# A change to a kernel

A Trainium2 kernel in raw Bass. Each change is traced through the code before it is run; then its result is given, and at the end why.

## The inputs

The reference program's inputs, by name, type and shape:

~~~text
L0_attn_x: float32 [8, 1024, 128]
L0_attn_qkv_w: float32 [128, 384]
L0_attn_qkv_b: float32 [384]
L0_attn_gate_w: float32 [128, 128]
L0_attn_gate_b: float32 [128]
L0_attn_ln_g: float32 [128]
L0_attn_ln_b: float32 [128]
L0_ffn_router_w: float32 [8, 128]
L0_ffn_router_b: float32 [8]
L0_ffn_temperature: float32 [1]
L0_ffn_wg: float32 [8, 128, 256]
L0_ffn_wp: float32 [8, 128, 256]
L0_ffn_wo: float32 [8, 256, 128]
~~~

## The kernel

This version passes the check below. Parts that the changes do not touch are left out, as marked.

~~~python
from contextlib import ExitStack
import concourse.bass as bass
from concourse import mybir
F32 = mybir.dt.float32
F32R = mybir.dt.float32r
BF16 = mybir.dt.bfloat16
I32 = mybir.dt.int32
U32 = mybir.dt.uint32
ALU = mybir.AluOpType
ACT = mybir.ActivationFunctionType
AX_X = mybir.AxisListType.X
LN_EPS = 1e-5
DEN_EPS = 1e-6
GATE_EPS = 1e-8
SINKHORN_ITERS = 3
TEMP_MIN = 0.1
BIG = 4.0
def sparse_block_kernel(nc, x, qkv_w, qkv_b, gate_w, gate_b, ln_g, ln_b,
                        router_w, router_b, temperature, wg, wp, wo, out):
    P = nc.NUM_PARTITIONS
    B, T, D = x.shape
    E, _, FF = wg.shape
    C = T // P
    NT = B * C
    G = 4
    GW = G * P
    NG = NT // G
    GB = C // G
    D1 = D + 1
    FB = FF // P
    NTOK = NT * P
    K = E - 1
    K2 = 2 * K
    W = 2 * P
    NBLOCK = NT // 2 + K - 1
    PAIRS = (NT - K + 1) // 2
    SINGLES = NT + K - 1 - 2 * PAIRS
    NE = PAIRS + SINGLES
    NB = 10
    AHEAD = 2
    LEAD = 6
    SOON = 52
    PACK = 8
    NPACK = -(-NE // PACK)
    BASE, Z = slice(0, D), slice(D, 2 * D)
    GATE_UP, TOKEN, GATE_LOW, SLOT_UP = range(2 * D, 2 * D + 4)
    ROW_UP, ROW = 2 * D + 2, 2 * D + 4
    NOWHERE = 2 * NBLOCK * W
    LV, V1 = E + D1, slice(E, E + D1)
    HIGH, LOW, DOWN = slice(0, 2 * FF), slice(2 * FF, 4 * FF), slice(4 * FF, 4 * FF + FB * D)
    W_EXPERT = DOWN.stop
    assert D == P and C == 8 and GB == 2 and FB == 2 and K * NT <= 512
    x_view = x.rearrange("b (c p) d -> b p c d", p=P)
    out_rows = out.rearrange("b t d -> (b t) d")
    by_lower = nc.dram_tensor("by_lower", ((NBLOCK + 1) * W, ROW), F32).ap()
    by_upper = nc.dram_tensor("by_upper", ((NBLOCK + 1) * W, ROW_UP), F32).ap()
    FIRST_PASS = [*range(LEAD), *range(PAIRS, NE), *range(LEAD, PAIRS)]
    def listed(n):
        return FIRST_PASS[n] if n < NE else n - NE
    def width(n):
        return 1 + (listed(n) < PAIRS)
    def tiles_before(n):
        return sum(width(m) for m in range(n))
    def pairs_before(n):
        return sum(width(m) == 2 for m in range(n))
    def gone_after(n):
        return 16 * sum(width(m) for m in range(n % NB, n + 1, NB))
    with ExitStack() as ctx:
        def sb(name, shape, dt=F32):
            return ctx.enter_context(nc.sbuf_tensor(name, shape, dt))
        def sem(name):
            return ctx.enter_context(nc.semaphore(name))
        def steps(names):
            return [sem(name) for name in names.split()]
        rows = sb("rows", [P, NT, ROW])
        with ExitStack() as late:
            def last_use(name, shape, dt=F32):
                return late.enter_context(nc.sbuf_tensor(name, shape, dt))
            with nc.sbuf_tensor("w_plain", [P, 2, 4 * FF], F32) as w_plain:
                pass
            w_now = last_use("w_now", [P, 2, 4 * FF], F32R)
            row = last_use("row", [P, NB, 2, ROW])
            with nc.sbuf_tensor("xT_plain", [P, 2, W], F32) as xT_plain:
                pass
            xT_high = last_use("xT_high", [P, 2, W], F32R)
        with nc.sbuf_tensor("z_split", [P, NT, P], F32R) as z_split:
            pass
        zT = sb("zT", [P, NT, P])
        ident = sb("ident", [P, P])
        ones = sb("ones", [P, P])
        causal = sb("causal", [P, P])
        minus = sb("minus", [P, P])
        blank = sb("blank", [P, ROW])
        with nc.sbuf_tensor("w_high", [P, 4 * D], F32R) as w_high:
            pass
        w_raw = sb("w_raw", [P, 4 * D])
        w_in = sb("w_in", [P, 4 * D])
        with nc.sbuf_tensor("w_low", [P, 4 * D], F32R) as w_low:
            pass
        w_sum = sb("w_sum", [P, 4 * D])
        bias_row = sb("bias_row", [P, 4 * D])
        g_col = sb("g_col", [P, 1])
        b_col = sb("b_col", [P, 1])
        b_wide = sb("b_wide", [P, P])
        rw_raw = sb("rw_raw", [E, D])
        rw_turned = sb("rw_turned", [P, E])
        rw_centred = sb("rw_centred", [P, E])
        rb = sb("rb", [P, E])
        rbt = sb("rbt", [P, E])
        temp = sb("temp", [P, 1])
        temp_c = sb("temp_c", [P, 1])
# ... lines 112 to 158 left out
        lead_late = sb("lead_late", [1, LEAD])
        lead_need = sb("lead_need", [1, LEAD], I32)
        pair_sum = sb("pair_sum", [K2, 1], I32)
        pair_no = sb("pair_no", [K2, 1], I32)
        pairs_f = sb("pairs_f", [K2, 1])
        single_f = sb("single_f", [K2, 1])
        bounds = sb("bounds", [1, 3, 2, K + 1])
        len_s = sb("len_s", [1, 2, K])
        blocks_before = sb("blocks_before", [1, 2, K + 1])
        len_b = sb("len_b", [1, 2, K])
        single_from = sb("single_from", [1, 2, K + 1])
        pair_end = sb("pair_end", [1, K])
        pair_len = sb("pair_len", [1, K - 1])
        row_tile = sb("row_tile", [1, 2, NE], I32)
        before_class = sb("before_class", [K2, K2])
        ones_h = sb("ones_h", [P, P], BF16)
        tile_h = sb("tile_h", [K2, P], BF16)
        before_h = sb("before_h", [P, P], BF16)
        cls = sb("cls", [P, 2, NT])
        member = sb("member", [P, 2, K, NT], BF16)
        placed = sb("placed", [P, 2, NT, K])
        tile_sum = sb("tile_sum", [NT, K2], BF16)
        class_sum = sb("class_sum", [K2, 1], I32)
        class_tiles = sb("class_tiles", [K2, 1], I32)
        class_tilesf = sb("class_tilesf", [K2, 1])
        class_before = sb("class_before", [K2, K2], BF16)
        slot = sb("slot", [P, 2, NT])
        slot_u = sb("slot_u", [P, NT], U32)
        on_placed = placed[0:1].rearrange("o a t k -> o (a t k)")
        in_later = on_placed[:, 0:2 * NE * (K - 1)].rearrange("o (a n k) -> o a n k", a=2, k=K - 1)
        single_later = on_placed[:, 500:500 + 2 * SINGLES * (K + 1)].rearrange("o (a n k) -> o a n k", a=2, k=K + 1)
        single_part = on_placed[:, 700:700 + 2 * SINGLES * (K - 1)].rearrange("o (a n k) -> o a n k", a=2, k=K - 1)
        pair_part = rB[0:1].rearrange("o t e -> o (t e)")[:, 0:2 * NE * (K - 1)]\
            .rearrange("o (a n k) -> o a n k", a=2, k=K - 1)
        assert 500 >= 2 * NE * (K - 1) and 700 >= 500 + 2 * SINGLES * (K + 1) and 2 * K * NT >= 700 + 2 * SINGLES * (K - 1)
        spare = rA[0:1].rearrange("o t e -> o (t e)")
        entry_cls = spare[:, 0:2 * NPACK * PACK].rearrange("o (a n) -> o a n", a=2)
        shifted = spare[:, 2 * NPACK * PACK:4 * NPACK * PACK].rearrange("o (r k) -> o r k", k=PACK)
        pair_sum_s = spare[:, 200:200 + 2 * NE].rearrange("o (a n) -> o a n", a=2)
        tile_f = spare[:, 300:300 + 2 * NE].rearrange("o (a n) -> o a n", a=2)
        single_cls, single_tile, change = (
            spare[:, at:at + 2 * SINGLES].rearrange("o (a n) -> o a n", a=2) for at in (400, 430, 460))
        assert 4 * NPACK * PACK <= 200 and 2 * NE <= 100 and 2 * SINGLES <= 30
        powers = sb("powers", [1, PACK])
        packed = sb("packed", [1, 2 * NPACK])
        packed_no = sb("packed_no", [1, 2 * NPACK], I32)
        need = sb("need", [1, PAIRS])
        need_first = sb("need_first", [1, PAIRS])
        need_no = sb("need_no", [1, PAIRS], I32)
        with ExitStack() as early:
            def first(name, shape, dt=F32):
                return early.enter_context(nc.sbuf_tensor(name, shape, dt))
            th = first("th", [P, GW])
            kg = first("kg", [P, GW])
            ek = first("ek", [P, GW])
            rk = first("rk", [P, GW])
            eq = first("eq", [P, GW])
            kp = first("kp", [P, 2, G, P])
            qp = first("qp", [P, 2, G, P])
            ktok = first("ktok", [P, G, P])
            scores = first("scores", [P, 2, G, P])
            state = first("state", [P, C, D1])
            den = first("den", [P, G])
            rden = first("rden", [P, G])
        xT_low = sb("xT_low", [P, 2, W], F32R)
        relu = sb("relu", [P, 2, FB * W])
        hT = sb("hT", [P, 3, FB, W])
# ... lines 226 to 233 stand in the diff
            "stat_step var_ready sqrt_out scale_ready z_act z_dve z_pool zT_ready zT_act zT_dve base_done")
        lv_ready = [sem(f"lv_ready{g}") for g in range(NG)]
        (v_biased, w_lv_ready, lv_act, lv_dve) = steps("v_biased w_lv_ready lv_act lv_dve")
        ew_loaded = [sem(f"ew_loaded{e}") for e in range(E)]
        (route_dve, route_act, route_pe) = steps("route_dve route_act route_pe")
        (projections_rounded, projections_divided, z_rounded, z_divided) = steps(
            "projections_rounded projections_divided z_rounded z_divided")
        (g_ready, k_ready, q_ready, th_done, kg_done, ek_done, eq_done, kp_done, qp_done) = steps(
            "g_ready k_ready q_ready th_done kg_done ek_done eq_done kp_done qp_done")
        (a_ready, a_masked, kt_ready, kt_saved, s_ready, s_saved, o_ready, den_step, row_done,
         o_half, half_step, o_chunk, chunk_step) = steps(
            "a_ready a_masked kt_ready kt_saved s_ready s_saved o_ready den_step row_done "
            "o_half half_step o_chunk chunk_step")
        (whole_loaded, w_rounded, w_divided, class_counted, pack_ready, gate_step, gates_summed, gates_inverted) = steps(
            "whole_loaded w_rounded w_divided class_counted pack_ready gate_step gates_summed gates_inverted")
        row_in = [sem(f"row_in{q}") for q in range(NB)]
        row_out = [sem(f"row_out{q}") for q in range(NB)]
        (row_turned, xT_rounded, xT_ready, w_copied, g_up, u_up, relu_done, h_done, wo_done,
         y_saved, landed) = steps(
            "row_turned xT_rounded xT_ready w_copied g_up u_up relu_done h_done wo_done y_saved landed")
        WQ, WK, WG, WV = (slice(i * D, (i + 1) * D) for i in range(4))
        REST = slice(0, 3 * D)
        EARLY = 3
        SPLIT = EARLY + 2
        NCONST = 10 + 4 + 6 + 1
        FREED_BY = [((e + 1) * W_EXPERT - E * W_EXPERT + NT * LV - 1) // (G * LV) for e in range(E)]
        SPLIT_AFTER = {3: 0, 4: 1, 6: 2, 8: 3, 10: 4, 13: 5}
        assert all(n > FREED_BY[e] for n, e in SPLIT_AFTER.items()) and FREED_BY[E - 1] == NG - 1
        BLOCKS = [(0, C), (C, 2 * C)] + [(t0, t0 + 2 * C) for t0 in range(2 * C, NT, 2 * C)]
        block_of = {t // G: k for k, block in enumerate(BLOCKS) for t in range(*block)}
        ACT_Z, DVE_Z, POOL_Z = (0, 1, 3, 5, 8, 11, 13), (6, 14), (2, 4, 7, 9, 10, 12, 15)
        ACT_ZT, DVE_ZT = (0, 1, 2, 3, 4, 6, 7, 8, 9, 14, 13, 12), (5, 11, 10, 15)
        ACT_LV, DVE_LV = (0, 1, 2, 3, 5, 7, 8, 9, 10, 13, 12, 14, 15), (4, 6, 11)
        TURN_ORDER = (0, 1, 2, 3, 4, 5, 6, 7, 8, 9, 11, 10, 14, 13, 12, 15)
        TURN_BANKS = ((0, 3, 6, 9, 14, 15), (1, 4, 7, 11, 13), (2, 5, 8, 10, 12))
        LV_BANKS = ((0, 2, 4, 6, 8, 11, 13, 14), (1, 3, 5, 7, 9, 10, 12, 15))
        turn_bank = {g: 4 + at for at, line in enumerate(TURN_BANKS) for g in line}
        lv_bank = {g: 2 * at for at, line in enumerate(LV_BANKS) for g in line}
        turned_before = {g: line[i] for line in TURN_BANKS for i, g in enumerate(line[1:])}
        lv_before = {g: line[i] for line in LV_BANKS for i, g in enumerate(line[1:])}
        assert all(sorted(sum(lines, ())) == list(range(NG)) for lines in (
            (ACT_Z, DVE_Z, POOL_Z), (ACT_ZT, DVE_ZT), (ACT_LV, DVE_LV), TURN_BANKS, LV_BANKS))
        SHIFTED, TOKEN_MAX, DIAG, COL_SHIFTED = 14, 15, 19, 20
        ROUND = 5
        def col_summed(s):
            return COL_SHIFTED + ROUND * s + 1
        RANKED_STEP = col_summed(SINKHORN_ITERS - 1) + 14
        MEMBER_STEP = RANKED_STEP + 4
        TILE_SUM_STEP = MEMBER_STEP + 1
        CLASS_STEP = TILE_SUM_STEP + 4
        PLACED_STEP = CLASS_STEP + 2
        SLOTS_STEP = PLACED_STEP + 3
        WIDE_STEP = SLOTS_STEP + 9
        TABLES_STEP = WIDE_STEP + 43
        ROUTE_BANK = 2
        COUNT = slice(K * NT, K * NT + K2)
        SOON_COUNT = slice(K * NT + K2, K * NT + K2 + 1)
        WIDE = slice(464, 464 + 6 * (K + 1))
        LAST_BANKS = (6, 7, 3, 4)
        PLACES = [(0, ROUTE_BANK), (1, 4)]
        def group(n, of=zT):
            return of[:, n * G:(n + 1) * G, :].rearrange("p g t -> p (g t)")
        def z_high(n):
            return group(n % 2, z_split)
        def z_low(n):
            return group(n, z_split)
        def bank_q(n):
            return 1 if n <= EARLY else 2
        PE_COL_MAX, PE_COL_SPREAD, PE_COL_SUM = 1, 2, 3
        PE_COUNTS = PE_COL_SUM + SINKHORN_ITERS
        PE_CLASSES = PE_COUNTS + 1
        PE_SLOTS = PE_CLASSES + 1
        PE_WIDE = PE_SLOTS + 1
        def states_before(n):
            return (C - 1) * (n // GB) + G * (n % GB)
        def turn_of(n):
            return n // NB + 1
        def pack_reader(engine):
            packs = {}
            def expert(a, i):
                at = listed(a * NE + i)
                k = a * NPACK + at // PACK
                if k not in packs:
                    _, (packs[k],) = nc.values_load_multi_w_load_instructions(
                        packed_no[:, k:k + 1], engines=[engine], min_val=0, max_val=E ** PACK - 1, bass_reorder=False,
                        skip_runtime_bounds_check_because="eight class numbers below 8 in base 8")
                return (packs[k] >> (3 * (at % PACK))) & (E - 1)
            return expert
        block = ctx.enter_context(nc.Block())
        @block.sync
        def _(sp):
            for b in range(B):
                sp.dma_start(rows[:, b * C:(b + 1) * C, BASE], x_view[b]).then_inc(x_in[b], 16)
            def load_expert(e):
                sp.dma_start(w_expert[:, e, LOW][:, 0:FF], wg[e]).then_inc(ew_loaded[e], 16)
                sp.dma_start(w_expert[:, e, LOW][:, FF:2 * FF], wp[e]).then_inc(ew_loaded[e], 16)
                sp.dma_start(w_expert[:, e, DOWN].rearrange("p (b d) -> p b d", b=FB),
                             wo[e].rearrange("(b p) d -> p b d", p=P)).then_inc(ew_loaded[e], 16)
            load_expert(0)
            sp.wait_ge(const_ready, NCONST)
            sp.dma_start(by_lower.rearrange("(n p) r -> p n r", p=P),
                         blank[:].unsqueeze(1).to_broadcast([P, 2 * (NBLOCK + 1), ROW])).then_inc(lower_cleared, 16)
            sp.dma_start(by_upper.rearrange("(n p) r -> p n r", p=P),
                         blank[:, 0:ROW_UP].unsqueeze(1).to_broadcast([P, 2 * (NBLOCK + 1), ROW_UP])).then_inc(upper_cleared, 16)
            def load_row(n, source, columns):
                q, tiles = n % NB, width(n)
                if n >= NB:
                    sp.wait_ge(row_out[q], gone_after(n - NB))
                first = sp.value_load(row_tile[:, n // NE, listed(n):listed(n) + 1], min_val=0, max_val=2 * NBLOCK)
# ... lines 343 to 351 stand in the diff
                    sp.wait_ge(landed, NE)
                sp.dma_start(row[:, q, 0:tiles, 0:columns],
                             source.rearrange("(t p) r -> p t r", p=P)[:, bass.ds(first, tiles), :]).then_inc(row_in[q], 16)
            for e in range(1, E - 1):
                sp.wait_ge(o_ready, FREED_BY[e] + 1)
                load_expert(e)
            sp.wait_ge(route_dve, TABLES_STEP)
            for n in range(LEAD):
                load_row(n, by_lower, ROW)
            sp.wait_ge(o_chunk, G)
            sp.dma_start(w_whole[:, :, 0:FF], wg.rearrange("e p f -> p e f")).then_inc(whole_loaded, 16)
            sp.dma_start(w_whole[:, :, FF:2 * FF], wp.rearrange("e p f -> p e f")).then_inc(whole_loaded, 16)
            for n in range(LEAD, NE):
                if n == LEAD + 4:
                    load_expert(E - 1)
                load_row(n, by_lower, ROW)
            for n in range(NE, 2 * NE):
                load_row(n, by_upper, ROW_UP)
        @block.gpsimd
        def _(pool):
            pool.memset(ones[:], 1.0).then_inc(const_ready, 1)
            pool.memset(ident[:], 0.0).then_inc(const_ready, 1)
            pool.memset(minus[:], -1.0 / P).then_inc(const_ready, 1)
            pool.memset(minus_one[:], -1.0).then_inc(const_ready, 1)
            pool.memset(causal[:], 1.0).then_inc(const_ready, 1)
            pool.memset(ones_h[:], 1.0).then_inc(const_ready, 1)
            pool.memset(tile_h[:], float(W)).then_inc(const_ready, 1)
            pool.memset(before_h[:], 1.0).then_inc(const_ready, 1)
            pool.memset(before_class[:], 1.0).then_inc(const_ready, 1)
            def count_up(target, pattern, base, per_partition=0):
                return pool.iota(target, pattern=pattern, base=base, channel_multiplier=per_partition,
                                 allow_small_or_imprecise_dtypes=True).then_inc(const_ready, 1)
            count_up(rank[:], [[-1, E]], E)
            count_up(class_no[:], [[1, K]], 0)
            count_up(rows[:, :, TOKEN].bitcast(U32), [[P, NT]], 0, 1)
            pool.memset(blank[:], 0.0).then_inc(const_ready, 1)
            pool.memset(lv[:, :, LV - 1], 1.0).then_inc(const_ready, 1)
            pool.wait_ge(const_ready, NCONST - 7)
            pool.affine_select(out=ident[:], in_=ident[:], compare_op=ALU.not_equal, fill=1.0, base=0,
                               pattern=[[-1, P]], channel_multiplier=1).then_inc(const_ready, 1)
            pool.affine_select(out=causal[:], in_=causal[:], compare_op=ALU.is_ge, fill=0.0, base=0,
                               pattern=[[1, P]], channel_multiplier=-1).then_inc(const_ready, 1)
            pool.affine_select(out=before_h[:], in_=before_h[:], compare_op=ALU.is_ge, fill=0.0, base=-1,
                               pattern=[[1, P]], channel_multiplier=-1).then_inc(const_ready, 1)
            pool.affine_select(out=before_class[:], in_=before_class[:], compare_op=ALU.is_ge, fill=0.0, base=-1,
                               pattern=[[1, K2]], channel_multiplier=-1).then_inc(const_ready, 1)
            count_up(blank[:, TOKEN:TOKEN + 1].bitcast(U32), [[1, 1]], NOWHERE)
            count_up(blank[:, SLOT_UP:SLOT_UP + 1].bitcast(U32), [[1, 1]], NOWHERE)
            pool.wait_ge(const_ready, NCONST - 1)
            pool.memset(before_class[0:K, K:K2], 0.0).then_inc(const_ready, 1)
            pool.wait_ge(v_loaded, 16 * 4)
            pool.wait_ge(const_ready, NCONST)
            pool.tensor_scalar(b_wide[:], ones[:], b_col[:], 1.0 / P, ALU.mult, ALU.mult)
            pool.tensor_scalar(w_in[:, WV], w_raw[:, WV], g_col[:], None, ALU.mult).then_inc(w_scaled, 1)
            pool.tensor_scalar(bias_row[:, WV], bias_row[:, WV], 1.0 / P, None, ALU.mult).then_inc(w_step, 1)
            pool.wait_ge(w_scaled, 1)
            pool.wait_ge(w_step, 1)
            pool.tensor_tensor(bias_row[:, WV], bias_row[:, WV], w_in[:, WV], ALU.add).then_inc(v_biased, 1)
            def normalise(g):
                pool.wait_ge(scale_ready, block_of[g] + 1)
                for t in range(g * G, (g + 1) * G):
                    last = pool.tensor_scalar(rows[:, t, Z], rows[:, t, BASE], rs[:, 1, t:t + 1], z_off[:, t:t + 1],
                                              ALU.mult, ALU.add)
                last.then_inc(z_pool, 1)
            normalise(2)
            pool.wait_ge(w_loaded, 16 * 4)
            pool.tensor_scalar(w_in[:, REST], w_raw[:, REST], g_col[:], None, ALU.mult).then_inc(w_scaled, 1)
            pool.tensor_scalar(bias_row[:, REST], bias_row[:, REST], 1.0 / P, None, ALU.mult).then_inc(w_step, 1)
            normalise(4)
            normalise(7)
            pool.wait_ge(w_sum_saved, 1)
            pool.wait_ge(w_step, 2)
            pool.tensor_tensor(w_sum[:, REST], w_sum[:, REST], bias_row[:, REST], ALU.add).then_inc(w_step, 1)
            pool.wait_ge(w_step, 3)
            pool.tensor_tensor(w_in[:, REST], w_in[:, REST], w_sum[:, REST], ALU.add).then_inc(w_step, 1)
            pool.wait_ge(w_step, 4)
            pool.tensor_scalar(w_in[:, WK], w_in[:, WK], 0.5, None, ALU.mult).then_inc(w_step, 1)
            pool.tensor_scalar(w_in[:, WQ], w_in[:, WQ], 1.0 / P, None, ALU.add).then_inc(w_step, 1)
            normalise(9)
            normalise(10)
            normalise(12)
            normalise(15)
            for k in range(PACK):
                pool.memset(powers[:, k:k + 1], float(E ** k)).then_inc(pack_ready, 1)
            def table(target, pattern, base):
                pool.iota(target, pattern=pattern, base=base, channel_multiplier=0,
                          allow_small_or_imprecise_dtypes=True).then_inc(pack_ready, 1)
            table(pair_at[:, 0:PAIRS], [[1, PAIRS]], 0)
            table(pair_at[:, PAIRS:NE], [[1, SINGLES // 2], [0, 2]], PAIRS)
            table(tile_at[:, 0:PAIRS], [[2, PAIRS]], 0)
            table(tile_at[:, PAIRS:NE], [[1, SINGLES]], 2 * PAIRS)
            pool.memset(before_wide[:], 1.0).then_inc(pack_ready, 1)
            pool.wait_ge(pack_ready, PACK + 5)
            for a in range(2):
                pool.affine_select(out=before_wide[:, a], in_=before_wide[:, a], compare_op=ALU.is_ge, fill=0.0,
                                   base=a * K - 1, pattern=[[1, K + 1]], channel_multiplier=-1).then_inc(pack_ready, 1)
            pool.wait_ge(pack_ready, PACK + 7)
            pool.memset(before_wide[0:K, 1], 0.0).then_inc(pack_ready, 1)
            pool.wait_ge(scale_ready, len(BLOCKS) + 1)
            pool.wait_ge(z_act, len(ACT_Z))
            pool.wait_ge(z_dve, len(DVE_Z))
            pool.wait_ge(z_pool, len(POOL_Z))
            for n in range(NG):
                for t in range(n * G, (n + 1) * G):
                    last = pool.tensor_scalar(rows[:, t, BASE], rows[:, t, BASE], r1p[:, t:t + 1],
                                              base_off[:, t:t + 1], ALU.mult, ALU.add)
                last.then_inc(base_done, 1)
            gates_done = [0]
            def gate(ins):
                gates_done[0] += 1
                ins.then_inc(gate_step, 1)
                pool.wait_ge(gate_step, gates_done[0])
            pool.wait_ge(route_dve, RANKED_STEP)
            gate(pool.tensor_tensor(rC[:, :, 0:4], rC[:, :, 0:4], rC[:, :, 4:8], ALU.add))
            gate(pool.tensor_tensor(rC[:, :, 0:2], rC[:, :, 0:2], rC[:, :, 2:4], ALU.add))
            pool.tensor_tensor(first_low, is_low, top1, ALU.mult)
            pool.tensor_tensor(second_low, is_low, top2, ALU.mult)
            gate(pool.tensor_tensor(gate_scale, rC[:, :, 0], rC[:, :, 1], ALU.add))
            gate(pool.tensor_scalar(gate_scale, gate_scale, GATE_EPS, GATE_EPS, ALU.add, ALU.mult))
            gate(pool.tensor_tensor(gate_scale, gate_scale, top1, ALU.add))
            pool.tensor_tensor(gate_scale, gate_scale, top2, ALU.add).then_inc(gates_summed, 1)
            pool.tensor_tensor(top2, top2, second_low, ALU.subtract)
            gate(pool.tensor_tensor(top1, top1, first_low, ALU.subtract))
            gate(pool.tensor_tensor(first_low, first_low, top2, ALU.add))
            pool.wait_ge(gates_inverted, 1)
            gate(pool.tensor_tensor(gate_scale, gate_scale, root2[:], ALU.mult))
            pool.tensor_tensor(second_low, second_low, top1, ALU.add)
            gate(pool.tensor_tensor(gate_scale, gate_scale, root2[:], ALU.mult))
            pool.tensor_tensor(rows[:, :, GATE_LOW], first_low, gate_scale, ALU.mult)
            gate(pool.tensor_tensor(rows[:, :, GATE_UP], second_low, gate_scale, ALU.mult))
            pool.wait_ge(lower_cleared, 16)
# ... lines 483 to 497 stand in the diff
                for k in range(width(n)):
                    pool.wait_ge(y_saved, tiles_before(n) + k + 1)
                    pool.indirect_dma_start(by_upper, bass.IndirectOffsetOnAxis(
                        ap=row[:, q, k, SLOT_UP:SLOT_UP + 1].bitcast(U32), axis=0),
                        row[:, q, k, 0:ROW_UP], None, bounds_check=NBLOCK * W - 1, oob_is_err=False)\
                        .then_inc(row_out[q], 16)
                if n >= AHEAD:
                    pool.wait_ge(row_out[(n - AHEAD) % NB], gone_after(n - AHEAD))
                    pool.sem_inc(landed, 1)
            for n in range(NE - AHEAD, NE):
                pool.wait_ge(row_out[n % NB], gone_after(n))
                pool.sem_inc(landed, 1)
            for n in range(NE, 2 * NE):
                q = n % NB
                for k in range(width(n)):
                    pool.wait_ge(y_saved, tiles_before(n) + k + 1)
                    pool.indirect_dma_start(out_rows, bass.IndirectOffsetOnAxis(
                        ap=row[:, q, k, TOKEN:TOKEN + 1].bitcast(U32), axis=0),
                        row[:, q, k, BASE], None, bounds_check=NTOK - 1, oob_is_err=False)\
                        .then_inc(row_out[q], 16)
            for n in range(2 * NE - NB, 2 * NE):
                pool.wait_ge(row_out[n % NB], gone_after(n))
        @block.scalar
        def _(act):
            act.dma_start(rw_raw[:], router_w).then_inc(rw_loaded, 16)
            act.dma_start(rb[:], router_b.partition_broadcast(P)).then_inc(rw_loaded, 16)
            act.dma_start(temp[:], temperature.partition_broadcast(P)).then_inc(rw_loaded, 16)
            act.dma_start(g_col[:], ln_g.rearrange("(p a) -> p a", a=1)).then_inc(v_loaded, 16)
            act.dma_start(b_col[:], ln_b.rearrange("(p a) -> p a", a=1)).then_inc(v_loaded, 16)
            act.dma_start(w_raw[:, WV], qkv_w[:, 2 * D:3 * D]).then_inc(v_loaded, 16)
            act.dma_start(bias_row[:, WV], qkv_b[2 * D:3 * D].partition_broadcast(P)).then_inc(v_loaded, 16)
            def save_zT(g):
                act.wait_ge(zT_ready, TURN_ORDER.index(g) + 1)
                act.activation(zT[:, g * G:(g + 1) * G, :], psum[:, turn_bank[g], :].rearrange("p (g t) -> p g t", g=G),
                               ACT.Identity, bias=ones[:, 0:1]).then_inc(zT_act, 1)
            def root(k):
                t0, t1 = BLOCKS[k]
                act.wait_ge(var_ready, k + 1)
                act.activation(sq[:, :, t0:t1], va[:, :, t0:t1], ACT.Sqrt).then_inc(sqrt_out, 1)
            act.wait_ge(const_ready, NCONST)
            act.activation(rden[:, 0:1], ones[:, 0:1], ACT.Sqrt)
            def normalise(g):
                act.wait_ge(scale_ready, block_of[g] + 1)
                for t in range(g * G, (g + 1) * G):
                    last = act.activation(rows[:, t, Z], rows[:, t, BASE], ACT.Identity,
                                          bias=z_off[:, t:t + 1], scale=rs[:, 1, t:t + 1])
                last.then_inc(z_act, 1)
            def save_lv(g):
                act.wait_ge(lv_ready[g], 1)
                act.activation(lv[:, g * G:(g + 1) * G, 0:E + D].rearrange("p (b k) x -> p b k x", b=2),
                               psum[:, lv_bank[g]:lv_bank[g] + 2, 0:2 * (E + D)].rearrange("p b (k x) -> p b k x", k=2),
                               ACT.Copy).then_inc(lv_act, 1)
            root(0)
            act.dma_start(w_raw[:, 0:2 * D], qkv_w[:, 0:2 * D]).then_inc(w_loaded, 16)
            act.dma_start(w_raw[:, WG], gate_w).then_inc(w_loaded, 16)
            normalise(0)
            act.dma_start(bias_row[:, 0:2 * D], qkv_b[0:2 * D].partition_broadcast(P)).then_inc(w_loaded, 16)
            act.dma_start(bias_row[:, WG], gate_b.partition_broadcast(P)).then_inc(w_loaded, 16)
            normalise(1)
            root(1)
            save_zT(0)
            save_zT(1)
            normalise(3)
            save_lv(0)
            root(2)
# ... lines 563 to 737 left out
        def _(dve):
# ... lines 739 to 743 left out
                def link(ins):
                    step(ins)
                    dve.wait_ge(signal, count[0])
# ... lines 747 to 1045 left out
                link(dve.tensor_scalar(pair_sum[:], class_sum[:], -float(P), None, ALU.add))
                link(dve.tensor_scalar(pair_no[:], pair_sum[:], W.bit_length() - 1, None, ALU.arith_shift_right))
                link(dve.tensor_copy(pairs_f[:], pair_no[:]))
                link(dve.tensor_tensor(single_f[:], class_tilesf[:], pairs_f[:], ALU.subtract))
                dve.wait_ge(pack_ready, PACK + 8)
                step(dve.tensor_scalar(wide[:, 0], before_wide[:], pairs_f[:], None, ALU.mult))
                link(dve.tensor_scalar(soon_no[:], soon_sum[:], W.bit_length() - 1, None, ALU.arith_shift_right))
                link(dve.tensor_copy(soon_f[:], soon_no[:]))
                step(dve.tensor_scalar(wide[:, 2], before_wide[:], soon_f[:], None, ALU.mult))
                link(dve.tensor_scalar(wide[:, 1], before_wide[:], single_f[:], None, ALU.mult))
                assert chain[0] == WIDE_STEP, chain[0] - WIDE_STEP
            def save_bounds():
                dve.wait_ge(o_ready, EARLY + 1)
                dve.wait_ge(route_pe, PE_WIDE)
                link(dve.tensor_copy(bounds[:].rearrange("o w a k -> o (w a k)"), psum[0:1, 7, WIDE]))
            pairs_to, singles_to = bounds[:, 0], bounds[:, 1]
            entry_pairs, entry_singles = slice(0, PAIRS), slice(PAIRS, NE)
            def over_entries(values, count):
                return values.unsqueeze(2).to_broadcast([1, 2, count, values.shape[2]])
            def over_classes(values, classes):
                return values.unsqueeze(1).unsqueeze(3).to_broadcast([1, 2, values.shape[1], classes])
            def class_lengths():
                step(dve.tensor_tensor(len_s[:], singles_to[:, :, 1:], singles_to[:, :, 0:K], ALU.subtract))
                link(dve.tensor_tensor(blocks_before[:], pairs_to, singles_to, ALU.add))
                step(dve.tensor_tensor(len_b[:], blocks_before[:, :, 1:], blocks_before[:, :, 0:K], ALU.subtract))
                step(dve.scalar_tensor_tensor(single_from[:], pairs_to[:, :, K:K + 1].to_broadcast([1, 2, K + 1]), 2.0,
                                              singles_to, ALU.mult, ALU.add))
                link(dve.tensor_tensor(in_later, over_entries(pairs_to[:, :, 1:K], NE), over_classes(pair_at[:], K - 1),
                                       ALU.is_le))
                step(dve.tensor_scalar(pair_end[:], pairs_to[:, 0, 1:], float(PAIRS), None, ALU.min))
                link(dve.tensor_tensor(pair_part, in_later, over_entries(len_s[:, :, 0:K - 1], NE), ALU.mult))
            def pair_places():
                step(dve.memset(entry_cls[:, :, NE:], 0.0))
                step(dve.tensor_reduce(entry_cls[:, :, 0:NE], in_later, AX_X, ALU.add))
                link(dve.tensor_reduce(pair_sum_s, pair_part, AX_X, ALU.add))
                step(dve.tensor_tensor(pair_len[:], pair_end[:, 1:], pair_end[:, 0:K - 1], ALU.subtract))
                link(dve.scalar_tensor_tensor(tile_f, pair_sum_s, 2.0, tile_at[:].unsqueeze(1).to_broadcast([1, 2, NE]),
                                              ALU.mult, ALU.add))
            def single_places():
                link(dve.tensor_tensor(single_later, over_entries(single_from[:], SINGLES),
                                       over_classes(tile_at[:, entry_singles], K + 1), ALU.is_le))
                step(dve.tensor_reduce(single_cls, single_later[:, :, :, 1:K], AX_X, ALU.add))
                link(dve.tensor_tensor(single_part, single_later[:, :, :, 1:K], over_entries(len_b[:, :, 1:], SINGLES),
                                       ALU.mult))
                link(dve.tensor_reduce(single_tile, single_part, AX_X, ALU.add))
                link(dve.tensor_tensor(single_tile, single_tile, len_b[:, :, 0:1].to_broadcast([1, 2, SINGLES]), ALU.add))
                step(dve.tensor_scalar(single_tile, single_tile, -1.0, 2.0, ALU.add, ALU.mult))
                link(dve.tensor_tensor(single_cls, single_cls, entry_cls[:, :, entry_singles], ALU.subtract))
                step(dve.tensor_tensor(change, single_cls, single_later[:, :, :, 0], ALU.mult))
                link(dve.tensor_tensor(single_tile, single_tile, tile_f[:, :, entry_singles], ALU.subtract))
            def choose_singles():
                step(dve.tensor_tensor(entry_cls[:, :, entry_singles], entry_cls[:, :, entry_singles], change, ALU.add))
                link(dve.tensor_tensor(single_tile, single_tile, single_later[:, :, :, 0], ALU.mult))
                link(dve.tensor_tensor(tile_f[:, :, entry_singles], tile_f[:, :, entry_singles], single_tile, ALU.add))
                link(dve.scalar_tensor_tensor(change, tile_f[:, :, entry_singles], -2.0 * NBLOCK, single_later[:, :, :, K],
                                              ALU.add, ALU.mult))
                link(dve.tensor_tensor(tile_f[:, :, entry_singles], tile_f[:, :, entry_singles], change, ALU.subtract))
                step(dve.tensor_copy(row_tile[:], tile_f))
                link(dve.tensor_scalar(entry_cls[:, 1, 0:NE], entry_cls[:, 1, 0:NE], 1.0, None, ALU.add))
            def lead_waits():
                soon_to = bounds[:, 2, 0]
                link(dve.tensor_tensor(soon_len[:], soon_to[:, 1:], soon_to[:, 0:K], ALU.subtract))
                link(dve.tensor_tensor(soon_end[:], pairs_to[:, 0, 0:K], soon_len[:], ALU.add))
                link(dve.tensor_tensor(soon_more[:], soon_end[:, 1:], soon_end[:, 0:K - 1], ALU.subtract))
                link(dve.tensor_tensor(lead_part[:], in_later[:, 0, 0:LEAD], soon_more[:].unsqueeze(1)
                                       .to_broadcast([1, LEAD, K - 1]), ALU.mult))
# ... lines 1112 to 1118 stand in the diff
                link(dve.tensor_reduce(packed[:], shifted, AX_X, ALU.add))
                step(dve.tensor_copy(packed_no[:], packed[:]))
                link(dve.tensor_tensor(pair_part[:, 0, entry_pairs], in_later[:, 1, entry_pairs],
                                       pair_len[:].unsqueeze(1).to_broadcast([1, PAIRS, K - 1]), ALU.mult))
                link(dve.tensor_reduce(need[:], pair_part[:, 0, entry_pairs], AX_X, ALU.add))
                link(dve.tensor_scalar(need_first[:], need[:], pair_end[:, 0:1], float(LEAD), ALU.add, ALU.max))
                link(dve.tensor_scalar(need_no[:], need_first[:], float(SINGLES), None, ALU.add))
                assert chain[0] == TABLES_STEP, chain[0] - TABLES_STEP
            def divide_expert(e):
                dve.wait_ge(w_rounded, e + 1)
                dve.tensor_tensor(w_split[:, e, LOW], w_expert[:, e, LOW], w_split[:, e, HIGH].bitcast(F32), ALU.subtract)\
                   .then_inc(w_divided, 1)
            TABLES = {5: class_lengths, 6: pair_places, 8: single_places, 9: choose_singles, 10: lead_waits, 11: entry_numbers}
            for n in range(EARLY, NG):
                if n == EARLY:
                    finish(n - 1)
                else:
                    finish_half(n - 1, 0)
                    if n == EARLY + 1:
                        save_bounds()
                    finish_half(n - 1, 1)
                mask(n)
                if n == EARLY:
                    pair_bounds()
                    divide_projections()
                if n + 1 < NG:
                    gate_key(n + 1)
                    if SPLIT <= n + 2 < NG:
                        divide_z(n + 2)
                    query(n + 1)
                if n - 1 in SPLIT_AFTER:
                    divide_expert(SPLIT_AFTER[n - 1])
                if n in TABLES:
                    TABLES[n]()
                if n + 1 < NG:
                    key(n + 1)
            divide_expert(E - 2)
            for c in range(G):
                finish_last(c)
            def rest_xT(n):
                if width(n) == 1:
                    dve.wait_ge(row_turned, n + 1)
                    if n >= 2:
                        dve.wait_ge(u_up, n - 1)
                    dve.tensor_copy(xT_plain[:, n % 2, 0:P], psum[:, 6 + n % 2, 0:P]).then_inc(xT_ready, 1)
                    return
                dve.wait_ge(xT_rounded, pairs_before(n) + 1)
                dve.tensor_tensor(xT_low[:, n % 2], psum[:, 6 + n % 2, 0:W], xT_high[:, n % 2].bitcast(F32),
                                  ALU.subtract).then_inc(xT_ready, 1)
            def product(n):
                dve.wait_ge(relu_done, n + 1)
                dve.wait_ge(u_up, n + 1)
                if n >= 3:
                    dve.wait_ge(wo_done, n - 2)
                if width(n) == 1:
                    dve.tensor_tensor(hT[:, n % 3, :, 0:P], relu[:, n % 2, 0:FF].rearrange("p (f t) -> p f t", f=FB),
                                      psum[:, 2 * (n % 2), FF:2 * FF].rearrange("p (f t) -> p f t", f=FB), ALU.mult)\
                       .then_inc(h_done, 1)
                    return
                dve.tensor_tensor(hT[:, n % 3].rearrange("p f t -> p (f t)"), relu[:, n % 2],
                                  psum[:, 2 * (n % 2) + 1, :], ALU.mult).then_inc(h_done, 1)
            def save_y(n):
                dve.wait_ge(wo_done, n + 1)
                by = (GATE_LOW, GATE_UP)[n // NE]
                for k in range(width(n)):
# ... lines 1184 to 1202 left out
        def _(pe):
            pe.wait_ge(rw_loaded, 16 * 3)
            pe.wait_ge(const_ready, NCONST)
# ... lines 1206 to 1360 left out
            def route_totals():
                pe.wait_ge(route_dve, TILE_SUM_STEP)
                pe.matmul(psum[0:K2, ROUTE_BANK, SOON_COUNT], tile_sum[:], before_h[0:NT, SOON:SOON + 1],
# ... lines 1364 to 1553 left out
~~~

## The check

Each version is built for the chip and then run in the instruction-level simulator with its race detector on. The run must end, and the outputs must be finite and agree with the reference within bounds. A version can fail by a data race, a semaphore race, a deadlock, NaN or inf, wrong values, a read of memory that it has not written, or a refusal by the build. The simulator fills memory that was never written with NaN and refuses most reads of bytes that still belong to an earlier tile. The race detector takes semaphore waits and drains, with what follows from them, as order. Queue order serves between TensorE's matmuls and transposes, except in the row-tile case below; on another engine it does not order a compute instruction's write after an earlier compute instruction's read, whatever the distance. It also counts as data races, when nothing orders them, two engines on one PSUM bank and 32-partition quadrant, reads included; two matmuls from different row tiles of one tiling mode into one bank and quadrant; and two Pool instructions in which different Q7 cores both read or both write the same 16 partitions, the cores being counted from each operand's start partition. A wait on an engine's compute instruction covers its earlier compute instructions. Most reads of SBUF or PSUM bytes last written under another tensor's name are refused, padding included.

## Change 1, to the kernel above

~~~diff
--- before.py
+++ after.py
@@ -226,8 +226,8 @@
         w_whole = sb("w_whole", [P, E, 2 * FF])
         psum = ctx.enter_context(nc.psum_tensor("psum", [P, 8, 512], F32))
         x_in = [sem(f"x_in{b}") for b in range(B)]
-        (v_loaded, w_loaded, const_ready, lower_cleared, upper_cleared, scattered_soon, scattered_late, arrived) = steps(
-            "v_loaded w_loaded const_ready lower_cleared upper_cleared scattered_soon scattered_late arrived")
+        (v_loaded, w_loaded, const_ready, lower_cleared, upper_cleared, scattered) = steps(
+            "v_loaded w_loaded const_ready lower_cleared upper_cleared scattered")
         (rw_loaded, rw_pe, rw_step, w_scaled, w_summed, w_sum_saved, w_step) = steps(
             "rw_loaded rw_pe rw_step w_scaled w_summed w_sum_saved w_step")
         (stat_step, var_ready, sqrt_out, scale_ready, z_act, z_dve, z_pool, zT_ready, zT_act, zT_dve, base_done) = steps(
@@ -343,9 +343,9 @@
                 if n == 0:
                     sp.wait_ge(q_ready, NG - 1)
                 if n < LEAD:
-                    sp.wait_ge(arrived, sp.value_load(lead_need[:, n:n + 1], min_val=1, max_val=2))
+                    sp.wait_ge(scattered, sp.value_load(lead_need[:, n:n + 1], min_val=16 * SOON, max_val=16 * NT))
                 if n == LEAD:
-                    sp.wait_ge(arrived, 2)
+                    sp.wait_ge(scattered, 16 * NT)
                 if NE <= n < NE + PAIRS:
                     sp.wait_ge(landed, sp.value_load(need_no[:, n - NE:n - NE + 1], min_val=1, max_val=NE))
                 if n == NE + PAIRS:
@@ -483,15 +483,12 @@
             pool.wait_ge(route_dve, SLOTS_STEP)
             for n in range(NG):
                 for t in range(n * G, (n + 1) * G):
+                    if t == SOON:
+                        pool.wait_ge(scattered, 16 * SOON)
                     pool.wait_ge(row_done, t + 1)
                     pool.indirect_dma_start(by_lower, bass.IndirectOffsetOnAxis(ap=slot_u[:, t:t + 1], axis=0),
                                             rows[:, t, :], None)\
-                        .then_inc(scattered_soon if t < SOON else scattered_late, 16)
-                    if t == SOON:
-                        pool.wait_ge(scattered_soon, 16 * SOON)
-                        pool.sem_inc(arrived, 1)
-            pool.wait_ge(scattered_late, 16 * (NT - SOON))
-            pool.sem_inc(arrived, 1)
+                        .then_inc(scattered, 16)
             pool.wait_ge(upper_cleared, 16)
             for n in range(NE):
                 q = n % NB
@@ -1112,7 +1109,7 @@
                 link(dve.tensor_reduce(lead_sum[:], lead_part[:], AX_X, ALU.add))
                 link(dve.scalar_tensor_tensor(lead_late[:], lead_sum[:], soon_end[:, 0:1], pair_at[:, 0:LEAD],
                                               ALU.add, ALU.is_le))
-                link(dve.tensor_scalar(lead_need[:], lead_late[:], 1.0, None, ALU.add))
+                link(dve.tensor_scalar(lead_need[:], lead_late[:], 16.0 * (NT - SOON), 16.0 * SOON, ALU.mult, ALU.add))
             def entry_numbers():
                 link(dve.tensor_tensor(shifted, entry_cls.rearrange("o a (r k) -> o (a r) k", k=PACK),
                                        powers[:].unsqueeze(1).to_broadcast([1, 2 * NPACK, PACK]), ALU.mult))
~~~

### Trace

1. The hunks in order.
 - Semaphores: `scattered_soon`, `scattered_late` and `arrived` go; one `scattered` is created.
 - SP `load_row`: for `n < LEAD` the wait is now on `scattered` with a loaded value bounded by `16 * SOON` and `16 * NT`; for `n == LEAD` it is `16 * NT`.
 - Pool scatter loop: `wait_ge(scattered, 16 * SOON)` is placed before transfer `t == SOON`; every scatter into `by_lower` adds 16 to `scattered`. The two Pool waits on the old names and both `sem_inc(arrived, 1)` are removed.
 - DVE `lead_waits`: `lead_need` becomes `lead_late * 16.0 * (NT - SOON) + 16.0 * SOON`.

2. Numbers. `K * NT <= 512`, and the comment about class numbers below 8 gives E = 8, so K = 7. The DVE/ACT/Pool group assertion ends at group 15, so NG = 16 and NT = 64. Then PAIRS = (64 - 7 + 1) // 2 = 29, SINGLES = 64 + 6 - 58 = 12, NE = 41. SOON = 52, so 16 * SOON = 832, 16 * NT = 1024 and 16 * (NT - SOON) = 192.

3. `lead_need`. `lead_late` comes from `ALU.is_le`, so it is 0 or 1. The new line gives 0 * 192 + 832 = 832 or 1 * 192 + 832 = 1024. Both are exact in fp32 and convert to the I32 tile without rounding. The operands are a [1, 6] SBUF tile with two immediates, a form used elsewhere, as in `single_tile ... -1.0, 2.0, ALU.add, ALU.mult`. The bounds `min_val=16 * SOON, max_val=16 * NT` hold both values. It is still one `link`, so the `TABLES_STEP` assertion keeps its count, and SP loads the value only after `sp.wait_ge(route_dve, TABLES_STEP)`.

4. Pool loop by hand. At t = 0, after `row_done >= 1`, scatter 0 is issued. Through t = 51, 52 scatters are issued without a wait between them on `scattered`. Their increments can arrive in any order, since the Trainium skill's DMA page says up to 16 engines finish independently and only the full count proves landing. At t = 52 Pool waits for 832. Nothing past scatter 51 has been issued, so 832 means 52 full sets of 16. Then scatters 52 to 63 are issued, bringing the total to 1024.

5. Could SP's wait for 832 be met by increments from scatter 52 or later while an early one is still in flight? This is the hazard the same skill page warns of, where two transfers in flight share a semaphore and the later one's early completions fill the count. Here an increment from scatter 52 exists only after Pool has passed its own wait at 832, which needs every increment of 0 to 51. So a value above 832 implies that the first 52 have landed. SP may wake at 832, 900 or 1024; in each case the same 52 transfers are covered. The line `if t == SOON: pool.wait_ge(scattered, 16 * SOON)` closes it, because it stands before the issue rather than after it as in the old loop.

6. SP's wait for 1024, both through `lead_need` and at `n == LEAD`. The total number of increments is exactly 64 * 16, so 1024 needs all of them. No wait lies strictly between 832 and 1024, where the last twelve would be ambiguous. Nothing clears the semaphore. Later waits on it are at equal or lower thresholds, and the value never falls.

7. Is an increment after 832 unordered with SP's wait for 832 a semaphore race? The increments that can meet the threshold are always the first 832; the later ones follow from Pool's wait on those. A detector that takes waits, with what follows from them, as order has the edge it needs. How it treats a register-valued threshold on a DMA semaphore is not printed, but `landed` is also waited on through a loaded value. This is the one point with residual doubt.

8. Data reach. For `n < LEAD`, reads of `by_lower` may overlap scatters 52 to 63 when the threshold is 832. The choice between soon and all is made by the same `lead_late`: the old value 1 meant that the first 52 had landed and 2 meant all, the new ones mean the same. Tile numbers and addresses are untouched. From `n == LEAD` on, every scatter is covered.

9. Removed Pool waits: `scattered_soon` after t = 52, and `scattered_late` before the `by_upper` loop. Did the last one protect something Pool does next? Pool waits `upper_cleared`, then `y_saved` for each tile before scattering `row[...]` into `by_upper`. The late scatters read `rows` and `slot_u` and write `by_lower`; the next Pool transfers read `row` and write `by_upper`. `row` overlays other storage: w_now 8192 + row 10 * 2 * 260 * 4 = 20800 + xT_high 2048 = 31040 bytes, all inside the 32768 bytes of `z_split` allocated after `rows`. It therefore touches neither `rows` nor `slot_u`. No printed line rewrites `rows` after `row_done`.

10. End of run: SP's `wait_ge(scattered, 16 * NT)` precedes every load from LEAD on, and the final outputs depend on those, so no scatter is left outstanding.

11. Deadlock. Pool's new wait needs only scatters already issued. Those need `lower_cleared` and `slot_u`, both already waited for. SP's waits need Pool to issue all 64, which needs `row_done` up to 64 from DVE. Does DVE or PE need SP's row loads for that? SP is ordered after `load_expert(1..6)` here as before, and the expert loads precede the row waits. `load_expert(E - 1)` and the `w_whole` loads come after LEAD loads that could already wait for all scatters in the passing code, through `arrived >= 2`. Pool's stop before scatter 52 delays only transfers, so no cycle forms.

12. Leftover names: the printed lines use no `arrived`, `scattered_soon` or `scattered_late` any more. Left-out regions belong mainly to ACT, DVE and PE, and their contents cannot be judged.

13. Forecast. No certain fault is found. The riskiest new access is SP's read of `by_lower` after a threshold of 832 on a semaphore shared with scatters 52 to 63; Pool's wait for 832 before issuing scatter 52 closes it. If it failed, a semaphore race report at that threshold would be the likely form. A pass is expected.

Verdict before the run: it passes the check (chance of passing: 80 in 100).

### Result

The version passed the check. It also gave the right result on a Trainium2 chip.

## Why change 1 passed

A near version failed with a semaphore race:

~~~text
SemaphoreRace: SP (I-10630) waits for semaphore $114 scattered_late >= 1, which can be met by Pool (I-2079) (incremented it to 16) and also by Pool (I-2091) (incremented it to 64): on hardware the wait may pass after either.
~~~

From that version to this one (the hunks that bear on the fault; 2 others are left out):

~~~diff
--- before.py
+++ after.py
@@ -344,9 +343,8 @@
                 if n == 0:
                     sp.wait_ge(q_ready, NG - 1)
-                    sp.wait_ge(scattered_soon, 16 * SOON)
                 if n < LEAD:
-                    sp.wait_ge(scattered_late, sp.value_load(lead_need[:, n:n + 1], min_val=1, max_val=ALL_LATE))
+                    sp.wait_ge(scattered, sp.value_load(lead_need[:, n:n + 1], min_val=16 * SOON, max_val=16 * NT))
                 if n == LEAD:
-                    sp.wait_ge(scattered_late, ALL_LATE)
+                    sp.wait_ge(scattered, 16 * NT)
                 if NE <= n < NE + PAIRS:
                     sp.wait_ge(landed, sp.value_load(need_no[:, n - NE:n - NE + 1], min_val=1, max_val=NE))
@@ -486,8 +484,10 @@
             for n in range(NG):
                 for t in range(n * G, (n + 1) * G):
+                    if t == SOON:
+                        pool.wait_ge(scattered, 16 * SOON)
                     pool.wait_ge(row_done, t + 1)
                     pool.indirect_dma_start(by_lower, bass.IndirectOffsetOnAxis(ap=slot_u[:, t:t + 1], axis=0),
                                             rows[:, t, :], None)\
-                        .then_inc(scattered_soon if t < SOON else scattered_late, 16)
+                        .then_inc(scattered, 16)
             pool.wait_ge(upper_cleared, 16)
             for n in range(NE):
@@ -1110,5 +1110,5 @@
                 link(dve.scalar_tensor_tensor(lead_late[:], lead_sum[:], soon_end[:, 0:1], pair_at[:, 0:LEAD],
                                               ALU.add, ALU.is_le))
-                link(dve.tensor_scalar(lead_need[:], lead_late[:], ALL_LATE - 1.0, 1.0, ALU.mult, ALU.add))
+                link(dve.tensor_scalar(lead_need[:], lead_late[:], 16.0 * (NT - SOON), 16.0 * SOON, ALU.mult, ALU.add))
             def entry_numbers():
                 link(dve.tensor_tensor(shifted, entry_cls.rearrange("o a (r k) -> o (a r) k", k=PACK),
~~~

The risk is that six early loads take a threshold from a register while every scatter counts on one semaphore. The Trainium skill's DMA page says two transfers in flight on one semaphore can fill each other's count.

`lead_need` is 832 or 1024. Pool's `pool.wait_ge(scattered, 16 * SOON)` stands before scatter 52 is issued, so only scatters 0 to 51 can raise the count to 832. The value 1024 is 64 times 16 and needs every scatter. Neither threshold falls where some in-flight scatters could stand in for others.

The near version put the last twelve on `scattered_late`, with no wait on it between their issues. Its `lead_need` was 1 or `ALL_LATE` (`ALL_LATE - 1.0, 1.0`), whose definition is not printed; the full count of twelve scatters is 192. The message names SP's wait for `scattered_late >= 1`, which an increment to 16 and a later one to 64 can both meet. The count of 64 is the fourth late scatter's. The rule comes from the message: a wait must not be satisfiable by different increments that nothing orders.

There the first 52 rows had their own wait, `sp.wait_ge(scattered_soon, 16 * SOON)`, so the value 1 asked for no particular late row. Whether that race harmed data on a chip was not run. Here the change replaces that threshold by 832 and adds Pool's gate.

The trace in hindsight. Step 5 decided it, with step 6 for the total; both give the real cause. Step 6's sentence "Later waits on it are at equal or lower thresholds" holds only for waits after one for 1024, the wait that step discusses. After a wait for 832, SP can still wait for `16 * NT` = 1024, which is higher; the conclusion stands because 1024 needs all 64 scatters. The other numbers recount: 832, 192, 1024, 29, 12, 41 and 31040 of 32768 bytes. The pass settles step 7's doubt about a register-valued threshold for this check, and the chip run gave a right result. Step 11 assigns `row_done` to DVE, whose increment is in left-out lines. Step 12 also leaves unseen regions open; the build and run settle both here.

To carry over. When several DMAs count on one semaphore, check for each threshold, each value of a loaded one included, that it is either the full sum of all DMAs that ever count on the semaphore, or the full sum of the first ones, with the increments of every later DMA ordered after that wait or after the increments of the first ones, as here, where the issuing engine waits for that same sum before it issues the next DMA.
